# A change to a kernel

A Trainium2 kernel in raw Bass. Each change is traced through the code before it is run; then its result is given, and at the end why.

## The inputs

The reference program's inputs, by name, type and shape:

~~~text
x: float32 [32, 56, 128]
ctx_1024: float32 [32, 1500, 128]
L0_attn_Wq: float32 [128, 128]
L0_attn_Wk: float32 [128, 128]
L0_attn_Wv: float32 [128, 128]
L0_attn_Wa: float32 [128, 16]
L0_attn_Wg: float32 [128, 128]
L0_attn_Wo: float32 [128, 128]
L0_attn_A_log: float32 [16]
L0_attn_dt_bias: float32 [16]
L0_attn_rms_w: float32 [8]
L0_xattn_Wq: float32 [128, 128]
L0_xattn_bq: float32 [128]
L0_xattn_Wk: float32 [128, 128]
L0_xattn_bk: float32 [128]
L0_xattn_Wv: float32 [128, 128]
L0_xattn_bv: float32 [128]
L0_ffn_Wr: float32 [8, 128]
L0_ffn_Wg: float32 [8, 512, 128]
L0_ffn_Wu: float32 [8, 512, 128]
L0_ffn_Wd: float32 [8, 128, 512]
L1_attn_wq: float32 [128, 128]
L1_attn_wk: float32 [128, 128]
L1_attn_wv: float32 [128, 128]
L1_attn_wo: float32 [128, 128]
L1_xattn_Wq: float32 [128, 128]
L1_xattn_bq: float32 [128]
L1_xattn_Wk: float32 [128, 128]
L1_xattn_bk: float32 [128]
L1_xattn_Wv: float32 [128, 128]
L1_xattn_bv: float32 [128]
L1_xattn_Wo: float32 [128, 128]
L1_xattn_bo: float32 [128]
L1_ffn_router_w: float32 [128, 8]
L1_ffn_w1: float32 [8, 128, 512]
L1_ffn_b1: float32 [8, 512]
L1_ffn_w2: float32 [8, 512, 128]
L1_ffn_b2: float32 [8, 128]
L1_ffn_sw1: float32 [128, 512]
L1_ffn_sb1: float32 [512]
L1_ffn_sw2: float32 [512, 128]
L1_ffn_sb2: float32 [128]
~~~

## The kernel

This version passes the check below. Parts that the changes do not touch are left out, as marked.

~~~python
from contextlib import ExitStack
import numpy as np
import concourse.bass as bass
from concourse import mybir
F32 = mybir.dt.float32
F32R = mybir.dt.float32r
ALU = mybir.AluOpType
ACT = mybir.ActivationFunctionType
AX_X = mybir.AxisListType.X
B, L, D = 32, 56, 128
NT = B * L
S = 1500
H, DH = 16, 8
G, HG = 4, 4
# ... lines 15 to 17 left out
ST, SW = 12, S // 12
SB = 500
E, F = 8, 512
# ... lines 21 to 77 left out
    def inc(self, instruction):
        instruction.then_inc(self.sem, 1)
    def wait(self, engine, slot, k=None):
        k = self.per if k is None else k
        engine.wait_ge(self.sem, slot * self.per + (self.credit * self.per + k))
def give(engine, *flows):
    for f in flows:
        engine.sem_inc(f.sem, f.credit * f.per)
def rolled(engine, n, slot, lag=None, slot2=None):
# ... lines 87 to 112 left out
class Shared:
    def semaphore(self, name):
        self.semaphores.append(self.nc.alloc_semaphore(name=name))
        return self.semaphores[-1]
def normalize(g, tag):
    nc = g.nc
    with ExitStack() as ctx:
        sem = lambda n: g.semaphore(f"{tag}_{n}")
        sq = ctx.enter_context(nc.sbuf_tensor(f"{tag}_sq", [128, NT], F32))
        sd = ctx.enter_context(nc.sbuf_tensor(f"{tag}_sd", [128, NT], F32))
        centred, squared, var_done, logged, rooted, normed = (
# ... lines 124 to 155 left out
def setup(g):
    nc = g.nc
    with ExitStack() as ctx:
        stream_in, filled = g.semaphore("stream_in"), g.semaphore("filled")
# ... lines 160 to 191 left out
def retention(g):
    nc, c_ = g.nc, g.c
    with ExitStack() as ctx:
        sem = lambda n: g.semaphore(f"ret_{n}")
        sb = lambda n, s, t=F32: ctx.enter_context(nc.sbuf_tensor(f"ret_{n}", s, t))
# ... lines 197 to 199 left out
        ot = sb("ot", [128, NT])
# ... lines 201 to 203 left out
        projected, squared, summed, rooted, scaled, v_made = (
            sem(n) for n in ("projected", "squared", "summed", "rooted", "scaled", "v_made"))
        a_done, v_step, s_step, sums_begun = sem("a_done"), sem("v_step"), sem("s_step"), sem("sums_begun")
        limited, logged, cleared = sem("limited"), sem("logged"), sem("cleared")
# ... lines 208 to 306 left out
        flow = lambda n, per=1: Flow(sem(n), per)
        v_all = sem("v_all")
        parted, spreadq, dmade, v_copied, d_out, exped, scored, weighed, pved, own = (
# ... lines 310 to 331 left out
                            mm = nc.tensor.matmul(g.ps[:, 4 + k, 0:CW], c_["after"], dm[u][:, 8 * k:8 * k + 8, :], start=False, stop=True)
# ... lines 333 to 401 left out
        with nc.Block() as block:
# ... lines 403 to 426 left out
            def _(dve):
                for c in range(CH):
                    dve.wait_ge(rooted2, c + 1)
                    nc.vector.tensor_tensor(chunk(ot, c), chunk(ot, c), chunk(sq2, c), ALU.mult).then_inc(normed2, 1)
                    dve.wait_ge(normed2, c + 1)
                    dve.wait_ge(gated, c + 1)
                    nc.vector.scalar_tensor_tensor(out=chunk(ot, c), in0=chunk(ot, c), scalar=g.w["rms_w"][:, 0:1], in1=chunk(gt, c),
                                                   op0=ALU.mult, op1=ALU.mult).then_inc(gmul, 1)
# ... lines 435 to 438 left out
def project_back(g, tag, weight, source, bias=None):
    nc = g.nc
    with ExitStack() as ctx:
        projected, added = (g.semaphore(f"{tag}_{n}") for n in ("projected", "added"))
# ... lines 443 to 458 left out
def context_attention(g):
    nc, c_ = g.nc, g.c
    scale = 1.0 / float(np.float32(D) ** 0.5)
    with ExitStack() as ctx:
        sem = lambda n: g.semaphore(f"ctx_{n}")
        flow = lambda n, per=1: Flow(sem(n), per)
        sb = lambda n, s, t=F32: ctx.enter_context(nc.sbuf_tensor(f"ctx_{n}", s, t))
        qq = sb("qq", [128, 2, NT])
        zt = sb("zt", [128, NT])
        q_out, q_done, k_out, k_done = sem("q_out"), sem("q_done"), sem("k_out"), sem("k_done")
        with nc.Block() as block:
            @block.tensor
            def _(pe):
                for c in range(CH):
                    nc.tensor.matmul(g.bank(c)[:, 0:CW], g.w["XWq"][:], chunk(g.xn, c), start=True, stop=True).then_inc(q_out, 1)
                for c in range(CH):
                    pe.wait_ge(q_done, c + 1)
                    nc.tensor.matmul(g.bank(4 + c)[:, 0:CW], g.w["XWkT"][:], chunk(qq[:, 0, :], c), start=True, stop=True).then_inc(k_out, 1)
# ... lines 477 to 483 left out
            def _(act):
                for c in range(CH):
                    act.wait_ge(k_out, c + 1)
                    nc.scalar.copy(chunk(qq[:, 1, :], c), g.bank(4 + c)[:, 0:CW]).then_inc(k_done, 1)
# ... lines 488 to 490 left out
        ct = sb("ct", [128, 3, SB])
# ... lines 492 to 497 left out
        parted, turned, c_copied, scored, peaked, exped, inverted, p_turned, p_copied, pved, divided, z_turned, z_copied = (
# ... lines 499 to 501 left out
        with nc.Block() as block:
# ... lines 503 to 513 left out
            def _(pe):
# ... lines 515 to 518 left out
                def turn_weights(p, u):
                    exped.wait(pe, p)
# ... lines 521 to 526 left out
                def weigh(p, w):
                    z_copied.wait(pe, p - 1)
                    for n in range(3):
                        p_copied.wait(pe, p, n + 1)
                        for t in range(4 * n, 4 * n + 4):
                            for k in range(2):
                                mm = nc.tensor.matmul(g.bank(7)[64 * k:64 * k + L, SUMS], pt[:, t, 64 * k:64 * k + L], cx[w][k][:, t, :],
                                                      start=(t == 0), stop=(t == ST - 1), skip_group_check=True)
                    pved.inc(mm)
                def slot(p, w, f):
# ... lines 537 to 551 left out
                    exped.wait(pe, p - 1)
# ... lines 553 to 569 left out
            def _(act):
                give(act, c_copied, exped)
                def straighten(p, u):
                    if not isinstance(p, int) or p >= 2:
                        scored.wait(act, p - 2)
                    act.dma_start(cd[u][:], g.d["ctxT"][p * 2].rearrange("p (n s) -> p n s", n=3)).then_inc(straight[u], 16)
                def exponentials(p, u):
                    peaked.wait(act, p)
                    p_turned.wait(act, p - 2)
                    inverted.wait(act, p - 2)
                    exped.inc(nc.scalar.activation(pr[u][:].rearrange("p (n s) -> p n s", n=3), g.ps[:, 4:7, 0:SB], ACT.Exp,
                                                   bias=small[:, u, 2:3], scale=scale, accum_out=small[:, u, 3:4]))
                def slot(p, w, f):
                    straighten(p, w % 2)
                    if not (isinstance(p, int) and p == 0):
                        exponentials(p - 1, (w - 1) % 2)
                        scored.wait(act, p - 1)
# ... lines 587 to 592 left out
            def _(dve):
# ... lines 594 to 599 left out
                def copy_weights(p, u):
                    exped.wait(dve, p)
# ... lines 602 to 608 left out
                def divide(p, u):
                    pved.wait(dve, p)
                    inverted.wait(dve, p)
                    z_turned.wait(dve, p - 1)
                    divided.inc(v.tensor_scalar(z[:], g.bank(7)[:, SUMS], small[:, u, 4:5], None, ALU.mult))
                def peaks(p, u):
                    scored.wait(dve, p)
                    exped.wait(dve, p - 2)
                    c = g.bank(6)[:, SB + 4:SB + 5]
                    peaked.inc(v.tensor_reduce(small[:, u, 0:1], g.ps[:, 4:7, 0:SB], mybir.AxisListType.XY, ALU.max))
                    peaked.wait(dve, p, 1)
                    peaked.inc(v.tensor_tensor(small[:, u, 1:2], small[:, u, 0:1], c, ALU.add))
                    peaked.wait(dve, p, 2)
                    peaked.inc(v.tensor_scalar(small[:, u, 2:3], c, small[:, u, 1:2], scale, ALU.subtract, ALU.mult))
                def slot(p, w, f):
                    u = w % 2
                    scored.wait(dve, p - 2)
# ... lines 626 to 636 left out
                divide(PAIRS - 1, 1)
                copy_sums(PAIRS - 1)
                z_copied.wait(dve, PAIRS - 1)
        project_back(g, "ctxo", g.w["XWv"][:], zt[:], g.w["Xbv"][:, 0:1])
class Ahead:
    def __init__(self, g, ctx, tag, n, fetch):
        nc = g.nc
# ... lines 644 to 649 stand in the diff
        self.xh, self.xl = sb("xh", [128, NT], F32R), sb("xl", [128, NT], F32R)
        self.loaded = [sem(f"loaded{u}") for u in range(2)]
        self.x_high, self.x_low, self.rounding, self.kept = sem("x_high"), sem("x_low"), sem("rounding"), sem("kept")
        self.w_high, self.w_low = Flow(sem("w_high"), n), Flow(sem("w_low"), n)
    def load(self, sp, e, u):
# ... lines 655 to 665 left out
        self.w_low.inc(pool.tensor_tensor(self.wl[u][:, k, :], self.raw[u][:, k, :], self.wh[u][:, k, :].bitcast(F32), ALU.subtract))
def choose(g, tag, router, ahead, capacity=None):
    nc, c_ = g.nc, g.c
    with ExitStack() as ctx:
        sem = lambda n: g.semaphore(f"{tag}_{n}")
# ... lines 671 to 676 stand in the diff
        rank = spread(c_["rank"], 1, TT)
        tiles = lambda k: g.bank(k)[:, 0:TT * E].rearrange("p (t e) -> p t e", e=E)
        with nc.Block() as block:
            @block.tensor
            def _(pe):
                for t in range(TT):
                    mm = nc.tensor.matmul(g.bank(0)[:, t * E:t * E + E], g.xn[:, t * 128:t * 128 + 128], router, start=True, stop=True)
# ... lines 684 to 695 left out
            def _(pool):
                give(pool, ahead.w_high, ahead.w_low)
                for c in range(CH):
                    pool.wait_ge(ahead.x_high, c + 1)
                    nc.gpsimd.tensor_tensor(chunk(ahead.xl, c), chunk(g.xn, c), chunk(ahead.xh, c).bitcast(F32), ALU.subtract).then_inc(ahead.x_low, 1)
                for k in range(ahead.n):
                    ahead.high(nc.gpsimd, 0, 0, 0, k)
                    ahead.low(nc.gpsimd, 0, 0, k)
                pool.wait_ge(ahead.x_low, CH)
            @block.scalar
            def _(act):
                for c in range(CH):
                    nc.scalar.copy(chunk(ahead.xh, c), chunk(g.xn, c)).then_inc(ahead.x_high, 1)
                act.wait_ge(centred, 1)
                nc.scalar.activation(sc[:], tmp[:], ACT.Exp).then_inc(exped, 1)
# ... lines 711 to 723 stand in the diff
                v = nc.vector
                def step(instruction):
                    count[0] += 1
                    instruction.then_inc(stepped, 1)
                    dve.wait_ge(stepped, count[0])
                dve.wait_ge(logits_out, 1)
                step(v.tensor_reduce(row[:, 0, :], tiles(0), AX_X, ALU.max))
                v.tensor_tensor(tmp[:], tiles(0), wide(0), ALU.subtract).then_inc(centred, 1)
                dve.wait_ge(exped, 1)
# ... lines 733 to 773 left out
                v.tensor_tensor(w1[:], w1[:], wide(5), ALU.mult).then_inc(ready, 1)
def experts_relu(g, ahead):
# ... lines 776 to 778 left out
    with ExitStack() as ctx:
        sem = lambda n: g.semaphore(f"ffn_{n}")
        flow = lambda n, per=1: Flow(sem(n), per)
        sb = lambda n, s, t=F32: ctx.enter_context(nc.sbuf_tensor(f"ffn_{n}", s, t))
# ... lines 783 to 794 left out
        with nc.Block() as block:
            @block.sync
            def _(sp):
                def slot(e, u, h):
# ... lines 799 to 801 left out
                    if not later(e):
                        sp.wait_ge(ahead.kept, 16)
                    sp.dma_start(cb[u][:], spread(g.ct9_dram[e], 0, 128)).then_inc(weights[u], 16)
                rolled(sp, E, slot)
            @block.gpsimd
            def _(pool):
# ... lines 808 to 829 left out
                added.wait(pool, E - 1)
# ... lines 831 to 875 left out
            def _(dve):
# ... lines 877 to 882 left out
                def weigh(e, u, h, c):
                    down_out.wait(dve, e, FT * c + FT)
                    added.wait(dve, *((e, c) if c else (e - 1, CH)))
                    if c == 0:
                        dve.wait_ge(weights[u], 16 * h + 16)
                    weighted.inc(v.tensor_tensor(ow[:], g.bank(c)[:, 0:CW], chunk(cb[u], c), ALU.mult))
# ... lines 889 to 905 left out
def experts0(g):
    with ExitStack() as ctx:
# ... lines 908 to 912 left out
        ahead = Ahead(g, ctx, "ffn", 3, fetch)
        choose(g, "top0", g.w["FWrT"][:], ahead)
        experts_relu(g, ahead)
def causal_attention(g):
    nc, c_ = g.nc, g.c
    scale = DH ** -0.5
    with ExitStack() as ctx:
        sem = lambda n: g.semaphore(f"rot_{n}")
        flow = lambda n, per=1: Flow(sem(n), per, 4 if n in ("centred", "divided") else 2)
        sb = lambda n, s, t=F32: ctx.enter_context(nc.sbuf_tensor(f"rot_{n}", s, t))
        qt, va = sb("qt", [128, NT]), sb("va", [128, B, D])
        kt, ot = sb("kt", [128, NT]), sb("ot", [128, NT])
# ... lines 925 to 930 left out
        with nc.Block() as block:
# ... lines 932 to 951 left out
            def _(pool):
                nc.gpsimd.tensor_copy(unit[:], c_["ident"]).then_inc(laid, 1)
                nc.gpsimd.tensor_copy(hidden4[:].rearrange("p (h i) -> p h i", h=HG), spread(c_["hide"], 1, HG)).then_inc(laid, 1)
# ... lines 955 to 960 left out
            def _(act):
                for n in range(8):
                    act.wait_ge(v_made, n + 1)
                    nc.scalar.copy(va[:, 4 * n:4 * n + 4, :], g.bank(4 + n % 4)[:, 0:4 * D].rearrange("p (b d) -> p b d", d=D)).then_inc(v_kept, 1)
                act.wait_ge(v_kept, 8)
            @block.vector
            def _(dve):
                n = 0
                for c in range(CH):
                    for to in (qt[:], kt[:]):
# ... lines 971 to 974 left out
                        nc.vector.tensor_tensor(wide(turned[:, 1, :]), wide(g.bank(2 * (n % 2) + 1)[:, 0:CW]), by("sin"), ALU.mult).then_inc(half, 1)
# ... lines 976 to 984 left out
        parted, spreadk, v_copied, scored, peaked, centred, exped, summed, divided, p_turned, p_copied, pved, own = (
# ... lines 986 to 990 left out
        with nc.Block() as block:
            @block.gpsimd
            def _(pool):
                give(pool, spreadk, divided)
                def slot(p, u, w, scores, weights, sums, outputs):
                    if scores:
                        scored.wait(pool, p - 2)
                        k = kt[:, bass.ds(p * (2 * L), 2 * L)].rearrange("p (k i) -> p k i", k=2)
                        spreadk.inc(nc.gpsimd.tensor_tensor(kb[u][:], spread(k, 2, HG), head_mask4(c_, 2), ALU.mult))
                    if sums:
                        q, v = p - 2, (w + 2) % 4
                        summed.wait(pool, q)
# ... lines 1003 to 1006 left out
            def _(pe):
                give(pe, scored, p_turned, pved)
                def slot(p, u, w, scores, weights, sums, outputs):
# ... lines 1010 to 1020 left out
                    if outputs:
                        q = p - 3
                        p_copied.wait(pe, q)
                        v_copied.wait(pe, q)
                        own.wait(pe, q - 1)
# ... lines 1026 to 1046 left out
            def _(act):
                give(act, parted, v_copied, exped, p_copied, even_out)
                def slot(p, u, w, scores, weights, sums, outputs):
                    if scores:
                        scored.wait(act, p - 2)
# ... lines 1052 to 1068 left out
                    if outputs:
                        q = p - 3
                        pved.wait(act, q)
                        own.wait(act, q - 2)
# ... lines 1073 to 1075 left out
            def _(dve):
                give(dve, peaked, centred, summed, own)
                def slot(p, u, w, scores, weights, sums, outputs):
                    by_head = g.ps[:, 0:G, 0:HG * L].rearrange("p n (h i) -> p n h i", i=L)
                    if scores:
                        scored.wait(dve, p)
                        centred.wait(dve, p - 4)
                        peaked.inc(nc.vector.tensor_reduce(st[:, w, 0, :].rearrange("p (n h) -> p n h", n=G), by_head, AX_X, ALU.max))
                        peaked.wait(dve, p)
# ... lines 1085 to 1087 left out
                    if weights:
                        q = p - 1
                        exped.wait(dve, q)
# ... lines 1091 to 1093 left out
                        summed.wait(dve, q, 1)
                        summed.inc(nc.vector.reciprocal(st[:, v, 2, :], st[:, v, 1, :]))
                    if outputs:
# ... lines 1097 to 1099 left out
                        own.inc(nc.vector.tensor_tensor(ot[:, bass.ds(q * (2 * L), 2 * L)], g.bank(7)[:, 0:2 * L], even[1 - u][:], ALU.add))
                staged4(dve, PAIRS, slot)
                own.wait(dve, PAIRS - 1)
        project_back(g, "roto", g.w["RwoT"][:], ot[:])
def head_attention(g):
    nc, c_ = g.nc, g.c
    scale = DH ** -0.5
    QW = HG * L
# ... lines 1108 to 1115 stand in the diff
        flow = lambda n, per=1: Flow(sem(n), per)
        sb = lambda n, s, t=F32: ctx.enter_context(nc.sbuf_tensor(f"hat_{n}", s, t))
        ct = [sb(f"ct{u}", [128, S]) for u in range(2)]
        kf, kl = sb("kf", [128, S]), sb("kl", [128, S], F32R)
        kh = [sb(f"kh{u}", [128, S], F32R) for u in range(2)]
        qm = [sb(f"qm{u}", [128, H, L], F32R) for u in range(2)]
        k3 = [sb(f"k3{u}", [128, G, S], F32R) for u in range(2)]
# ... lines 1123 to 1144 stand in the diff
                def spread_queries():
                    for n, part in enumerate((g.xn, g.xn, ql)):
                        if n == 0:
                            sp.wait_ge(q_full, CH)
                        if n == 2:
# ... lines 1150 to 1152 left out
                def slot(p, u, h, keys, maxima, sums):
                    if keys:
                        v_out.wait(sp, p - 2)
                        k_out.wait(sp, p - 2)
                        sp.dma_start(ct[u][:], g.d["ctxT"][p]).then_inc(loaded[u], 16)
                    if isinstance(p, int) and p == 1:
                        spread_queries()
                    if maxima:
                        q = p - 1
                        k_high.wait(sp, q)
                        k_low.wait(sp, q)
                        scored.wait(sp, q - 2)
                        for n, part in enumerate((kh[1 - u], kl, kh[1 - u])):
                            for j in range(G):
                                sp.dma_start(k3[1 - u][32 * n:32 * n + 32, j, :].bitcast(F32), part[32 * j:32 * j + 32, :].bitcast(F32)).then_inc(placed[1 - u], 16)
                staged(sp, B, slot)
            @block.tensor
            def _(pe):
                give(pe, v_out, peak_out, top_out, k_out, scored, summed, sum_out)
                for c in range(CH):
# ... lines 1173 to 1179 stand in the diff
                    if place not in PLACES[i]:
                        return
                    m = BEFORE[i] + PLACES[i].index(place)
                    r, c = peak_of(m)
                    if m == 0:
                        qm_made.wait(pe, q)
                    if r == 0:
                        k_high.wait(pe, q, c + 1)
                    peaked.wait(pe, *((q, m - 1) if m >= 2 else (q - 1, PEAKS)))
                    if m == 1:
                        shifted.wait(pe, q - 1)
                    peak_out.inc(nc.tensor.matmul(g.bank(PK + m % 2)[:, 0:SB], qm[u][:].rearrange("p h i -> p (h i)")[:, r * 128:r * 128 + 128],
                                                  kh[u][:, c * SB:(c + 1) * SB], start=True, stop=True))
                def weigh(q, u, t):
                    exped.wait(pe, q, t + 1)
                    if t == 0:
                        picked.wait(pe, q - 1)
                        v_copied.wait(pe, q)
                    for n, w in ((0, 3), (3, 1)):
# ... lines 1199 to 1205 stand in the diff
                    exped.wait(pe, *((q, t - 1) if t >= 2 else (q - 1, ST - 1 + t)))
                    for j in range(G):
                        mm = nc.tensor.matmul(g.bank(2 * (t % 2) + j // 2)[0:SW, (j % 2) * QW:(j % 2 + 1) * QW],
                                              k3[u][:, j, t * SW:(t + 1) * SW], q3[u][:, j, :], start=True, stop=True)
                    scored.inc(mm)
# ... lines 1211 to 1216 stand in the diff
                        mm = nc.tensor.matmul(g.bank(MISC)[0:SW, (i % 4) * D:(i % 4 + 1) * D], ct[u][:, i * SW:(i + 1) * SW],
                                              g.w["HWvT"][:], start=True, stop=True)
                    v_out.inc(mm)
                def some_keys(p, u, h, n):
# ... lines 1221 to 1272 stand in the diff
                    for n in range(2):
                        mm = nc.tensor.matmul(g.bank(c)[:, 0:CW], g.w[f"HWo{n}"][:], chunk(ot[:, n, :], c), start=(n == 0), stop=(n == 1))
# ... lines 1275 to 1310 stand in the diff
                pool.wait_ge(q_full, CH)
                def slot(p, u, h, keys, maxima, sums):
                    if maxima:
                        q = p - 1
                        if isinstance(p, int) and p == 1:
                            pool.wait_ge(q_in, 12 * 16)
                        scored.wait(pool, q - 2)
# ... lines 1318 to 1321 left out
                    if keys:
                        peak_out.wait(pool, p - 2)
                        qm_made.inc(nc.gpsimd.tensor_tensor(qm[u][:], spread(g.xn[:, bass.ds(p * L, L)], 1, H), spread(c_["head_of"], 2, L), ALU.mult))
                        if not isinstance(p, int) or p >= 1:
                            pool.wait_ge(placed[1 - u], 12 * 16 * (h + u))
                        for n in range(3):
                            cols = slice(n * SB, (n + 1) * SB)
                            k_high.wait(pool, p, n + 1)
                            k_full.wait(pool, p, n + 1)
# ... lines 1331 to 1333 left out
            def _(dve):
# ... lines 1335 to 1342 left out
                v.memset(g.bank(PV), 0.0).then_inc(filled, 1)
                for u in range(2):
                    v.memset(q3[u][96:128].bitcast(F32), 0.0).then_inc(filled, 1)
                    v.memset(vs[u][:, :, :, DH:V9], 1.0).then_inc(filled, 1)
                    v.memset(k3[u][96:128].bitcast(F32), 1.0).then_inc(filled, 1)
                def pick(q):
                    summed.wait(dve, q)
                    picked.wait(dve, q - 1)
                    own.inc(v.tensor_tensor(om[:], g.bank(PV)[:, 0:3 * L].rearrange("p (h i) -> p h i", h=3),
                                            spread(c_["head_of_three"], 2, L), ALU.mult))
                    own.wait(dve, q)
                    normed.wait(dve, q - 1)
                    picked.inc(v.tensor_reduce(on[:, 0, :], om[:].rearrange("p h i -> p i h"), AX_X, ALU.add))
                    picked.inc(v.tensor_copy(on[:, 1, :], g.bank(PV)[:, 3 * L:4 * L]))
# ... lines 1357 to 1387 stand in the diff
                            dve.wait_ge(filled, 7)
                        shifted.inc(v.tensor_tensor(q3[1 - u][96:96 + ROWS].rearrange("p g c -> p (g c)").rearrange("p (r x) -> p r x", r=ROWS),
# ... lines 1390 to 1395 stand in the diff
                for c in range(CH):
                    for n in range(2):
                        t = v.tensor_scalar(chunk(ot[:, n, :], c), chunk(ot[:, n, :], c), g.w["Hbv2"][:, n:n + 1], None, ALU.add)
                    t.then_inc(biased, 1)
                for c in range(CH):
# ... lines 1401 to 1422 left out
def experts_silu(g, ahead):
# ... lines 1424 to 1427 left out
    with ExitStack() as ctx:
        sem = lambda n: g.semaphore(f"moe_{n}")
        flow = lambda n, per=1: Flow(sem(n), per)
        sb = lambda n, s, t=F32: ctx.enter_context(nc.sbuf_tensor(f"moe_{n}", s, t))
# ... lines 1432 to 1445 left out
        with nc.Block() as block:
            @block.sync
            def _(sp):
                sp.wait_ge(tenthed, 1)
                sp.dma_start(g.ct9_dram[E:N], tenth[:]).then_inc(ahead.kept, 16)
                def slot(e, u, h):
# ... lines 1452 to 1455 left out
                    if isinstance(e, int) and e == 0:
                        sp.wait_ge(ahead.kept, 32)
                    sp.dma_start(cb[u][:], spread(g.ct9_dram[e], 0, 128)).then_inc(weights[u], 16)
# ... lines 1459 to 1521 left out
            def _(dve):
# ... lines 1523 to 1529 left out
                def weigh(e, u, h, c):
                    down_out.wait(dve, e, FT * c + FT)
                    added.wait(dve, *((e, c) if c else (e - 1, CH)))
                    if c == 0:
                        dve.wait_ge(weights[u], 32 * h + 32)
                    weighted.inc(v.scalar_tensor_tensor(out=ow[:], in0=g.bank(c)[:, 0:CW], scalar=b1[u][:, FT:FT + 1], in1=chunk(cb[u], c),
                                                        op0=ALU.add, op1=ALU.mult))
                    weighted.wait(dve, e, c + 1)
                    added.inc(v.tensor_tensor(chunk(g.xt, c), chunk(g.xt, c), ow[:], ALU.add))
# ... lines 1539 to 1550 left out
def experts1(g):
    with ExitStack() as ctx:
# ... lines 1553 to 1556 left out
        ahead = Ahead(g, ctx, "moe", 2, fetch)
# ... lines 1558 to 1594 left out
def decoder(nc, d, out, upto=99):
    g = Shared()
    g.nc, g.d, g.small = nc, d, list(SMALL)
    with ExitStack() as ctx:
        g.semaphores = []
        sb = lambda n, s, t=F32: ctx.enter_context(nc.sbuf_tensor(n, s, t))
        g.xt, g.xn = sb("xt", [128, NT]), sb("xn", [128, NT])
        _, at = constants()
        g.consts = sb("constants", [128, sum(w for _, w in at.values())])
        g.c = {k: g.consts[:, a:a + w] for k, (a, w) in at.items()}
        g.w = {n: sb(f"w_{n}", list(d[n].shape)) for n in g.small}
# ... lines 1606 to 1612 stand in the diff
                  (normalize, "n3"), (experts0,), (normalize, "n4"), (causal_attention,),
                  (normalize, "n5"), (head_attention,), (normalize, "n6"), (experts1,)]
        for f, *a in (stages[:upto] if isinstance(upto, int) else stages[upto[0]:upto[1]]):
            f(g, *a)
            if len(g.semaphores) > 70:
# ... lines 1618 to 1637 left out
~~~

## The check

Each version is built for the chip and then run in the instruction-level simulator with its race detector on. The run must end, and the outputs must be finite and agree with the reference within bounds. A version can fail by a data race, a semaphore race, a deadlock, NaN or inf, wrong values, a read of memory that it has not written, or a refusal by the build. The simulator fills memory that was never written with NaN and refuses most reads of bytes that still belong to an earlier tile.

## Change 1, to the kernel above

~~~diff
--- before.py
+++ after.py
@@ -644,6 +644,7 @@
         sem = lambda name: g.semaphore(f"{tag}_{name}")
         sb = lambda name, s, t=F32: ctx.enter_context(nc.sbuf_tensor(f"{tag}_{name}", s, t))
         self.n, self.fetch = n, fetch
+        self.ct = sb("ct", [E, NT])
         self.raw = [sb(f"raw{u}", [128, n, F]) for u in range(2)]
         self.wh = [sb(f"wh{u}", [128, n, F], F32R) for u in range(2)]
         self.wl = [sb(f"wl{u}", [128, n, F], F32R) for u in range(2)]
@@ -671,6 +672,7 @@
         sb = lambda n: ctx.enter_context(nc.sbuf_tensor(f"{tag}_{n}", [128, TT, E], F32))
         sc, hot1, hot2, rest, tmp, w1, w2, pos1, pos2, scan = (sb(n) for n in ("sc", "hot1", "hot2", "rest", "tmp", "w1", "w2", "pos1", "pos2", "scan"))
         row = ctx.enter_context(nc.sbuf_tensor(f"{tag}_row", [128, 8, TT], F32))
+        ct = ahead.ct
         logits_out, centred, exped, stepped, counted, ready, weights_out, copied = (
             sem(n) for n in ("logits_out", "centred", "exped", "stepped", "counted", "ready", "weights_out", "copied"))
         wide = lambda r: spread(row[:, r, :], 2, E)
@@ -711,13 +713,13 @@
                 act.wait_ge(weights_out, 1)
                 for k in range(4):
                     n = min(4, TT - 4 * k) * 128
-                    nc.scalar.copy(g.ct[:, k * 512:k * 512 + n], g.bank(5 + k if k < 3 else 0)[0:E, 0:n]).then_inc(copied, 1)
+                    nc.scalar.copy(ct[:, k * 512:k * 512 + n], g.bank(5 + k if k < 3 else 0)[0:E, 0:n]).then_inc(copied, 1)
                 act.wait_ge(copied, 4)
             @block.sync
             def _(sp):
                 ahead.load(sp, 0, 0)
                 sp.wait_ge(copied, 4)
-                sp.dma_start(g.ct9_dram[0:E], g.ct[:]).then_inc(ahead.kept, 16)
+                sp.dma_start(g.ct9_dram[0:E], ct[:]).then_inc(ahead.kept, 16)
             @block.vector
             def _(dve):
                 count = [0]
@@ -1108,8 +1110,8 @@
     V9 = DH + 1
     ROWS = H * L // 128
     PEAKS = ROWS * 3
-    IT = ST // 2
-    PLACES = [(0, 1, 2, 3), (1, 2, 3), (0, 1, 2, 3), (1, 2, 3), (0, 1, 2, 3), (0, 1, 2)]
+    IT = ST // 4
+    PLACES = [(0, 2, 3, 4, 5, 6, 7, 8), (0, 1, 2, 3, 4, 5, 6, 7), (0, 1, 2, 3, 4)]
     BEFORE = [sum(len(a) for a in PLACES[:i]) for i in range(IT)]
     with ExitStack() as ctx:
         sem = lambda n: g.semaphore(f"hat_{n}")
@@ -1123,22 +1125,22 @@
         q3 = [sb(f"q3{u}", [128, G, QW], F32R) for u in range(2)]
         qs = sb("qs", [96, G, NT])
         vs = [sb(f"vs{u}", [SW, ST, H, V9]) for u in range(2)]
-        pb = [sb(f"pb{k}", [SW, H * L]) for k in range(4)]
-        tops, top = sb("tops", [128, ROWS, 3]), sb("top", [128, ROWS])
-        om, on, rc = sb("om", [128, 3, L]), sb("on", [128, 2, L]), sb("rc", [128, 2, L])
+        pb = [sb(f"pb{k}", [SW, H * L]) for k in range(6)]
+        tops, top_ = sb("tops", [128, ROWS, 3]), sb("top", [128, ROWS])
+        om, on, rc = sb("om", [128, 3, L]), sb("on", [128, 2, L]), sb("rc", [128, 2 * L])
         ot = sb("ot", [128, 2, NT])
         loaded, placed = ([sem(f"{n}{u}") for u in range(2)] for n in ("loaded", "placed"))
         (qm_made, k_full, v_out, v_copied, q_spread, peak_out, peaked, topped, top_out, shifted, k_out, k_high, k_low,
-         scored, exped, summed, own, picked, sum_out, inverted, normed) = (flow(n, k) for n, k in (
+         scored, exped, summed, own, picked, sum_out, logged, inverted, normed) = (flow(n, k) for n, k in (
             ("qm_made", 1), ("k_full", 3), ("v_out", 3), ("v_copied", 3), ("q_spread", 1), ("peak_out", PEAKS), ("peaked", PEAKS),
             ("topped", 1), ("top_out", 1), ("shifted", 1), ("k_out", 3), ("k_high", 3), ("k_low", 3),
-            ("scored", ST), ("exped", ST), ("summed", ST), ("own", 1), ("picked", 2), ("sum_out", 1), ("inverted", 1), ("normed", 1)))
+            ("scored", ST), ("exped", ST), ("summed", ST), ("own", 1), ("picked", 2), ("sum_out", 1), ("logged", 1), ("inverted", 1), ("normed", 1)))
         projected, filled, added, biased = sem("projected"), sem("filled"), sem("added"), sem("biased")
         q_out, q_full, q_high, q_low, q_in = (sem(n) for n in ("q_out", "q_full", "q_high", "q_low", "q_in"))
         MISC, PV, PK, LAST = 7, 6, 4, 5
         qh, ql = ot[:, 0, :].bitcast(F32R), ot[:, 1, :]
         peak_of = lambda m: (m % ROWS, m // ROWS)
-        from_third = lambda p: not isinstance(p, int) or p >= 3
+        reached = lambda p, n: not isinstance(p, int) or p >= n
         with nc.Block() as block:
             @block.sync
             def _(sp):
@@ -1173,7 +1175,7 @@
                     nc.tensor.matmul(g.bank(c)[:, 0:CW], g.w["HWqT"][:], chunk(g.xn, c), start=True, stop=True).then_inc(q_out, 1)
                 def sum_weights(q):
                     picked.wait(pe, q)
-                    inverted.wait(pe, q - 1)
+                    logged.wait(pe, q - 1)
                     nc.tensor.matmul(g.bank(MISC)[:, 0:L], c_["spread_sum"], on[:, 0, :], start=True, stop=True)
                     sum_out.inc(nc.tensor.matmul(g.bank(MISC)[:, L:2 * L], c_["spread_sum4"], on[:, 1, :], start=True, stop=True))
                 def peak(q, u, i, place):
@@ -1199,7 +1201,7 @@
                         for j in range(G):
                             mm = nc.tensor.matmul(g.bank(PV)[32 * j:32 * j + V9 * w, n * L:(n + w) * L],
                                                   vs[u][:, t, HG * j + n:HG * j + n + w, :].rearrange("p h e -> p (h e)"),
-                                                  pb[t % 4][:, (HG * j + n) * L:(HG * j + n + w) * L],
+                                                  pb[t % 6][:, (HG * j + n) * L:(HG * j + n + w) * L],
                                                   start=(t == 0 and n == 0), stop=(t == ST - 1), skip_group_check=True)
                     summed.inc(mm)
                 def score(q, u, t):
@@ -1211,6 +1213,7 @@
                 def values(q, u, n):
                     if n == 0:
                         k_full.wait(pe, q)
+                        logged.wait(pe, q - 3)
                     else:
                         v_copied.wait(pe, q, n)
                     for i in range(4 * n, 4 * n + 4):
@@ -1221,52 +1224,63 @@
                     if n == 0:
                         pe.wait_ge(loaded[u], 16 * h + 16)
                         v_copied.wait(pe, p - 1)
-                        inverted.wait(pe, p - 3)
                     else:
                         k_full.wait(pe, p, n)
                     k_out.inc(nc.tensor.matmul(g.bank(MISC)[:, 0:SB], g.w["HWkT"][:], ct[u][:, n * SB:(n + 1) * SB], start=True, stop=True))
                 def slot(p, u, h, keys, maxima, sums):
                     for i in range(IT):
-                        if maxima:
-                            peak(p - 1, 1 - u, i, 0)
-                        if sums:
-                            if i == 0:
-                                if isinstance(p, int) and p == 2:
-                                    pe.wait_ge(filled, 7)
-                                q_spread.wait(pe, p - 2)
-                                shifted.wait(pe, p - 2)
-                                pe.wait_ge(placed[u], 12 * 16 * h)
-                            score(p - 2, u, 2 * i)
-                        if maxima:
-                            peak(p - 1, 1 - u, i, 1)
-                        if sums:
-                            score(p - 2, u, 2 * i + 1)
-                        if maxima:
-                            peak(p - 1, 1 - u, i, 2)
-                            if i < 3:
-                                values(p - 1, 1 - u, i)
-                        if keys and i >= 3 and i < IT - 1:
-                            some_keys(p, u, h, i - 3)
-                        if maxima:
-                            peak(p - 1, 1 - u, i, 3)
+                        def top(place):
+                            if maxima:
+                                peak(p - 1, 1 - u, i, place)
+                        def key_tile(t):
+                            if sums:
+                                score(p - 2, u, t)
+                        top(0)
+                        if sums and i == 0:
+                            if isinstance(p, int) and p == 2:
+                                pe.wait_ge(filled, 7)
+                            q_spread.wait(pe, p - 2)
+                            shifted.wait(pe, p - 2)
+                            pe.wait_ge(placed[u], 12 * 16 * h)
+                        key_tile(4 * i)
+                        top(1)
+                        if i == 0 and reached(p, 4):
+                            if keys:
+                                k_full.wait(pe, p - 1)
+                            sum_weights(p - 4)
+                        if i == 1 and maxima:
+                            values(p - 1, 1 - u, 2)
+                        if i == 2 and keys:
+                            some_keys(p, u, h, 1)
+                        top(2)
+                        key_tile(4 * i + 1)
+                        top(3)
+                        top(4)
                         if sums and i >= 1:
-                            weigh(p - 2, u, 2 * i - 2)
-                            weigh(p - 2, u, 2 * i - 1)
-                        elif sums and from_third(p):
-                            weigh(p - 3, 1 - u, ST - 2)
-                            weigh(p - 3, 1 - u, ST - 1)
+                            for t in range(4 * i - 4, 4 * i):
+                                weigh(p - 2, u, t)
+                        elif sums and reached(p, 3):
+                            for t in range(ST - 4, ST):
+                                weigh(p - 3, 1 - u, t)
                         if maxima and i == IT - 1:
                             topped.wait(pe, p - 1)
-                            top_out.inc(nc.tensor.matmul(g.bank(LAST)[96:96 + ROWS, 0:128], top[:], c_["minus_ident"], start=True, stop=True))
-                        if keys and i == IT - 1:
-                            some_keys(p, u, h, i - 3)
-                        if i == 2 and sums and from_third(p):
-                            if maxima:
-                                v_copied.wait(pe, p - 1)
-                            sum_weights(p - 3)
+                            top_out.inc(nc.tensor.matmul(g.bank(LAST)[96:96 + ROWS, 0:128], top_[:], c_["minus_ident"], start=True, stop=True))
+                        top(5)
+                        key_tile(4 * i + 2)
+                        top(6)
+                        if i == 0 and maxima:
+                            values(p - 1, 1 - u, 0)
+                        if i >= 1 and keys:
+                            some_keys(p, u, h, 2 * i - 2)
+                        top(7)
+                        key_tile(4 * i + 3)
+                        top(8)
+                        if i == 0 and maxima:
+                            values(p - 1, 1 - u, 1)
                 staged(pe, B, slot)
-                weigh(B - 1, 1, ST - 2)
-                weigh(B - 1, 1, ST - 1)
+                for t in range(ST - 4, ST):
+                    weigh(B - 1, 1, t)
+                sum_weights(B - 2)
                 sum_weights(B - 1)
                 pe.wait_ge(biased, CH)
                 for c in range(CH):
@@ -1275,36 +1289,60 @@
                     mm.then_inc(projected, 1)
             @block.scalar
             def _(act):
-                give(act, v_copied, k_full, k_high, exped)
+                give(act, v_copied, k_full, k_high, exped, logged, inverted)
                 for c in range(CH):
                     act.wait_ge(q_full, c + 1)
                     nc.scalar.copy(chunk(qh, c), chunk(g.xn, c)).then_inc(q_high, 1)
+                def invert(q):
+                    sum_out.wait(act, q)
+                    normed.wait(act, q - 1)
+                    logged.inc(nc.scalar.activation(rc[:], g.bank(MISC)[:, 0:2 * L], ACT.Ln))
+                    logged.wait(act, q)
+                    inverted.inc(nc.scalar.activation(rc[:], rc[:], ACT.Exp, scale=-1.0))
+                def exponential(q, t):
+                    scored.wait(act, q, t + 1)
+                    summed.wait(act, *((q, t - 5) if t >= 6 else (q - 1, ST - 5 + t)))
+                    exped.inc(nc.scalar.activation(pb[t % 6][:].rearrange("p (n i) -> p n i", n=2), g.ps[0:SW, 2 * (t % 2):2 * (t % 2) + 2, 0:2 * QW],
+                                                   ACT.Exp, scale=scale))
+                def copy_values(q, u, n):
+                    v_out.wait(act, q, n + 1)
+                    if n == 0:
+                        summed.wait(act, q - 2)
+                    v_copied.inc(nc.scalar.copy(vs[u][:, 4 * n:4 * n + 4, :, 0:DH],
+                                                g.bank(MISC)[0:SW, :].rearrange("p (t h e) -> p t h e", t=4, e=DH)))
+                def copy_keys(p, u, h, n):
+                    if n == 0:
+                        peak_out.wait(act, p - 2)
+                        if reached(p, 2):
+                            act.wait_ge(placed[u], 12 * 16 * h)
+                    k_out.wait(act, p, n + 1)
+                    k_high.inc(nc.scalar.activation(kh[u][:, n * SB:(n + 1) * SB], g.bank(MISC)[:, 0:SB], ACT.Identity, bias=g.w["Hbk"][:, 0:1]))
+                    k_low.wait(act, p - 1, n + 1)
+                    k_full.inc(nc.scalar.activation(kf[:, n * SB:(n + 1) * SB], g.bank(MISC)[:, 0:SB], ACT.Identity, bias=g.w["Hbk"][:, 0:1]))
                 def slot(p, u, h, keys, maxima, sums):
                     for i in range(IT):
                         if sums:
-                            q = p - 2
-                            for t in (2 * i, 2 * i + 1):
-                                scored.wait(act, q, t + 1)
-                                summed.wait(act, *((q, t - 3) if t >= 4 else (q - 1, ST - 3 + t)))
-                                exped.inc(nc.scalar.activation(pb[t % 4][:].rearrange("p (n i) -> p n i", n=2), g.ps[0:SW, 2 * (t % 2):2 * (t % 2) + 2, 0:2 * QW],
-                                                               ACT.Exp, scale=scale))
-                        if maxima and i < 3:
-                            v_out.wait(act, p - 1, i + 1)
-                            if i == 0:
-                                summed.wait(act, p - 3)
-                            v_copied.inc(nc.scalar.copy(vs[1 - u][:, 4 * i:4 * i + 4, :, 0:DH],
-                                                        g.bank(MISC)[0:SW, :].rearrange("p (t h e) -> p t h e", t=4, e=DH)))
-                        if keys and i >= 3:
-                            n = i - 3
-                            if n == 0:
-                                peak_out.wait(act, p - 2)
-                                if not isinstance(p, int) or p >= 2:
-                                    act.wait_ge(placed[u], 12 * 16 * h)
-                            k_out.wait(act, p, n + 1)
-                            k_high.inc(nc.scalar.activation(kh[u][:, n * SB:(n + 1) * SB], g.bank(MISC)[:, 0:SB], ACT.Identity, bias=g.w["Hbk"][:, 0:1]))
-                            k_low.wait(act, p - 1, n + 1)
-                            k_full.inc(nc.scalar.activation(kf[:, n * SB:(n + 1) * SB], g.bank(MISC)[:, 0:SB], ACT.Identity, bias=g.w["Hbk"][:, 0:1]))
+                            exponential(p - 2, 4 * i)
+                        if i == 0 and reached(p, 4):
+                            invert(p - 4)
+                        if i == 1 and maxima:
+                            copy_values(p - 1, 1 - u, 2)
+                        if i == 2 and keys:
+                            copy_keys(p, u, h, 1)
+                        if sums:
+                            exponential(p - 2, 4 * i + 1)
+                            exponential(p - 2, 4 * i + 2)
+                        if i == 0 and maxima:
+                            copy_values(p - 1, 1 - u, 0)
+                        if i >= 1 and keys:
+                            copy_keys(p, u, h, 2 * i - 2)
+                        if sums:
+                            exponential(p - 2, 4 * i + 3)
+                        if i == 0 and maxima:
+                            copy_values(p - 1, 1 - u, 1)
                 staged(act, B, slot)
+                invert(B - 2)
+                invert(B - 1)
             @block.gpsimd
             def _(pool):
                 give(pool, q_spread, qm_made, k_low)
@@ -1357,31 +1395,33 @@
                 def divide(q):
                     if isinstance(q, int) and q == 0:
                         dve.wait_ge(q_in, 12 * 16)
-                    sum_out.wait(dve, q)
-                    inverted.inc(v.reciprocal(rc[:], g.bank(MISC)[:, 0:2 * L].rearrange("p (n i) -> p n i", n=2)))
                     inverted.wait(dve, q)
-                    normed.inc(v.tensor_tensor(ot[:, :, bass.ds(q * L, L)], on[:], rc[:], ALU.mult))
-                give(dve, peaked, topped, shifted, own, picked, inverted, normed)
+                    normed.inc(v.tensor_tensor(ot[:, :, bass.ds(q * L, L)], on[:], rc[:].rearrange("p (n i) -> p n i", n=2), ALU.mult))
+                give(dve, peaked, topped, shifted, own, picked, normed)
                 def slot(p, u, h, keys, maxima, sums):
                     for i in range(IT):
-                        if sums and from_third(p):
-                            if i == 1:
-                                pick(p - 3)
-                            if i == 3:
-                                divide(p - 3)
                         if maxima:
                             q = p - 1
                             for m in range(BEFORE[i], BEFORE[i] + len(PLACES[i])):
+                                if m == 3 and reached(p, 4):
+                                    divide(p - 4)
+                                if m == 4 and reached(p, 3):
+                                    pick(p - 3)
                                 peak_out.wait(dve, q, m + 1)
                                 if m == 0:
                                     topped.wait(dve, q - 1)
                                 r, n = peak_of(m)
                                 peaked.inc(v.tensor_reduce(tops[:, r, n:n + 1], g.bank(PK + m % 2)[:, 0:SB], AX_X, ALU.max))
+                    if not maxima:
+                        if reached(p, 4):
+                            divide(p - 4)
+                        if sums:
+                            pick(p - 3)
                     if maxima:
                         q = p - 1
                         peaked.wait(dve, q)
                         top_out.wait(dve, q - 1)
-                        topped.inc(v.tensor_reduce(top[:], tops[:], AX_X, ALU.max))
+                        topped.inc(v.tensor_reduce(top_[:], tops[:], AX_X, ALU.max))
                         top_out.wait(dve, q)
                         scored.wait(dve, q - 2)
                         if isinstance(q, int) and q <= 1:
@@ -1390,6 +1430,7 @@
                                                     spread(g.bank(LAST)[96:96 + ROWS, 0:128], 1, ROWS),
                                                     spread(c_["own_chunk"][96:96 + ROWS, 0:ROWS], 2, 128), ALU.mult))
                 staged(dve, B, slot)
+                divide(B - 2)
                 pick(B - 1)
                 divide(B - 1)
                 normed.wait(dve, B - 1)
@@ -1606,7 +1647,6 @@
         g.eps_ln, g.eps_rms, g.eps_alpha = sb("eps_ln", [128, 1]), sb("eps_rms", [128, 1]), sb("eps_alpha", [128, 1])
         g.ps = ctx.enter_context(nc.psum_tensor("banks", [128, 8, 512], F32))
         g.bank = lambda k: g.ps[:, k, :]
-        g.ct = sb("ct", [E, NT])
         g.ct9_dram = nc.dram_tensor("all_expert_weights", [E + 1, NT], F32).ap()
         setup(g)
         stages = [(normalize, "n1"), (finish_weights,), (retention,), (normalize, "n2"), (context_attention,),
~~~

### Trace

1. Hunks in order.
 - `Ahead` gains `self.ct` [8, 1792].
 - `choose` writes it and DMAs from it instead of `g.ct`.
 - `IT` goes from 6 to 3, with a new `PLACES`.
 - `pb` goes from 4 to 6 buffers; `top` becomes `top_`; `rc` is flat [128, 112]; flow `logged` is added.
 - PE: `sum_weights` waits on `logged`; `pb[t % 6]`; `values` waits on `logged`; `some_keys` loses a wait; `slot` is rewritten over banks 0-7.
 - ACT: new `invert` with Ln and Exp; `slot` is reordered.
 - DVE: `divide` loses the reciprocal; divide and pick move to m == 3 and m == 4.
 - `decoder` drops `g.ct`.

2. `ct`: does every printed reader have a writer? `nc.scalar.copy(ct[:, ...]).then_inc(copied, 1)` runs four times, and `sp.wait_ge(copied, 4)` precedes the DMA. Both callers build an `Ahead` before `choose`. Any use of `g.ct` in omitted lines cannot be seen. In the head stage, space loses 7168 bytes of `g.ct` and gains two `pb` of 16*56*4 = 3584 bytes each, so the sum is level.

3. Peak counts: ROWS = 16*56/128 = 7, PEAKS = 21. `PLACES` lengths are 8 + 8 + 5 = 21 and `BEFORE` = 0, 8, 16. All places lie in 0..8 and ascend, so m ascends. `topped.wait(pe, p - 1)` at i = 2 follows top(4), which is m = 20. All peaks are issued by then, so DVE can reach `topped`.

4. `pb` ring: exp t reuses the buffer of t-6. For t = 6, `summed` (q, 1) means weigh 0 is complete. For t = 0, (q-1, 7) means weigh 6; for t = 5, (q-1, 12) means weigh 11. These counts are exact.
 Can they lock? In slot p, PE issues score 0 and 1, then weigh(p-3, 8..11), then score 2. Exp 2 needs (q-1, 9), which is already issued. In i = 1, score 5 needs `exped` 4, and weigh 0..3 needs `exped` up to 4, given by exp 3 of i = 0. Exp 6 needs weigh 0, issued before score 6. In i = 2, score 8 needs exps 0..6, score 11 needs exp 9, and exp 9 needs weigh 3. No cycle forms.

5. Sums chain, middle trip p = 10. DVE divide(6) at m = 3 waits `inverted` 6. ACT invert(6) waits `sum_out` 6, and PE sum_weights(6) waits `picked` 6, done in slot 9. Then pick(7) at m = 4 waits `summed` 7; PE issues weigh(7, 8..11) after top(4), which is m = 3. Peak m = 3 needs only `peaked` 2, so PE passes. The `on` buffer is overwritten by pick(7) only after divide(6), which follows sum_out(6). `rc` is rewritten only after `normed` q-1. The Exp waits on `logged` q before reading the Ln result.

6. Tail: p = 33 has only sums. PE does sum_weights(29), then 30 and 31. ACT inverts 29, 30, 31. DVE does divide(29), pick(30), divide(30), pick(31), divide(31). The counts match.

7. Bank MISC = 7, PE order per slot: sum_weights(p-4), values 0, values 1, values 2, keys 0, keys 1, keys 2. ACT reads in the same order. Within a slot:
 - values 0 waits `k_full` (q) and `logged` (q-3 = p-4), which covers the invert.
 - values 1 and 2 wait `v_copied` n.
 - keys 0 waits `v_copied` p-1; keys 1 and 2 wait `k_full` n.
 
 Across slots, sum_weights must wait for the read of keys 2 of the slot before:
 `if keys: k_full.wait(pe, p - 1)` and then `sum_weights(p - 4)`.
 For p = 4..31 the wait stands.

8. At p = 32, keys is false, since `ctxT[p]` has 32 entries, while maxima and sums hold. `reached(32, 4)` is true, so sum_weights(28) writes bank 7 columns 0..111 with no `k_full` wait. The last user was some_keys(31, 2) in slot 31. Its readers are ACT's two activations of `g.bank(MISC)[:, 0:SB]` in copy_keys(31, 2), giving `k_high` and `k_full`. Does another wait order them first?

9. PE's waits between some_keys(31, 2) and sum_weights(28):
 - score(29, 11): `exped` (29, 10), exp 9.
 - peak(31, m = 0): `qm_made` 31, `k_high` (31, 1), `peaked` (30, 21). Only the first key chunk is covered.
 - `q_spread` 30, `shifted` 30 and `placed` for q = 30. SP issues the latter after `k_high` 30, `k_low` 30 and `scored` 28. `shifted` follows `top_out` 30, which PE issued before some_keys(31, 2).
 - score(30, 0): `exped` (29, ST - 1 = 11), which is exps 0..10.
 - `picked` 28 and `logged` 27, both from early in slot 31.
 
 ACT's order in i = 2 is exp 8, copy_keys 1, exps 9 and 10, copy_keys 2, exp 11. Reaching `exped` 11 proves exp 10 complete, and copy_keys(31, 2) comes after exp 10. Only count 12 would prove it, and score(30, 1), which asks for that, comes after sum_weights.

10. Pool could help indirectly: `qm_made` 31 is incremented before Pool's `k_high.wait(pool, p, n + 1)` loop, so it proves nothing on chunk 2. `q_spread` 30 comes earlier still. PE therefore has no path from copy_keys(31, 2). The PSUM page of the Trainium skill says that TensorE writing and ScalarE reading one bank and quadrant at once is a collision, and the bytes overlap as well.

11. At p = 33, is the same missing wait harmful? The last reader is copy_values(31, 2) in slot 32, i = 1, before exps 5 and 6. score(31, 0) waits for exp 10 of q = 30, and ScalarE is strict FIFO, so that trip is ordered. At the tail, `logged` q-1 covers sum_weights(30) and (31).

12. Weighing: the deadlock suspicions close, counts agree, and space is level. What remains is one unordered pair at p = 32: the sum_weights(28) write of bank 7 against the ACT read of the last key chunk. The `keys` guard drops the wait one slot too early. DMA time behind `placed` may often separate them, but nothing orders them, so a race report is expected before any wrong value.

Verdict before the run: it fails with a data race (chance of passing: 13 in 100).

### Result

The version failed with a data race.

~~~text
PsumBankConflict: PSUM bank conflict (core 0): PE WRITE(banks) and the earlier Activation READ(banks) both use PSUM bank 7, partitions 0-31, and nothing orders them: the earlier instruction is Activation instruction #1191 and engine PE is only synchronized with Activation instructions through #1189.
Prior Instruction I-8851 : ACT Activation wait:S[hat_k_low]>=R[Activation_tmp_8744] out=[dt.float32@hat_kf_set+1000:[[1500, 128], [1, 500]]] in=[dt.float32@banks_set+3584:[[4096, 128], [1, 500]], dt.float32@w_Hbk_set:[[1, 128], [1, 1]], 1, 0] func=ActivationFunctionType.Identity  update:S[hat_k_full]++1
Current Instruction I-7993 :  PE Matmult wait:S[hat_logged]>=30 out=[dt.float32@banks_set+3584:[[4096, 128], [1, 56]]] in=[dt.float32@hat_on_set:[[112, 128], [1, 56]], dt.float32@constants_set+1391:[[1783, 128], [1, 128]]] start_tensor_calc=True stop_tensor_calc=True tile_size=(128, 128) tile_position=(0, 0) 
~~~

## Trying a fix

Steps 8 and 9 found it: `hat_logged` >= 30 fits `sum_weights(28)` at p = 32. #1191 is `k_full`'s read in `copy_keys(31, 2)`; #1189 is exp 10. The `keys` guard drops the wait; `maxima` keeps it at p = 32 and omits it at p = 33.

~~~diff
--- before.py
+++ after.py
@@ -1246,5 +1246,5 @@
                         top(1)
                         if i == 0 and reached(p, 4):
-                            if keys:
+                            if maxima:
                                 k_full.wait(pe, p - 1)
                             sum_weights(p - 4)
~~~

At p = 32 the wait asks for all three `k_full` counts of slot 31, which ACT gives without needing `sum_weights(28)`, so no cycle arises. At p = 33 `maxima` is false, so no count for a missing slot 32 is awaited; exp 10 already orders the last value copy. No space changes. The remaining risk is a later fault near the tail, or wrong values from the Ln and Exp inverse, hidden by this race. Chance of passing: 87 in 100.

The patched version passed the check.

The run confirms that the race is gone and that no later fault stops the check; it was not run on a chip. The patch cures the fault and keeps the whole change. It only makes `sum_weights(28)` wait for `k_full` 31, which `values(31, 0)` awaits later in that slot anyway. Matching `hat_logged` >= 30 to q = 28 assumes a default credit of 2 in `Flow`, a left-out line. No other place needs mending.

## Why change 1 failed

The deciding rule, from the message and the PSUM page of the Trainium skill, is that two engines may not use one bank and quadrant unordered.

The old kernel put `v_copied.wait(pe, p - 1)` under `if maxima:` before the sums. The value copies of that slot follow the key copies of the slot before on ACT, a strict FIFO.

On a chip an overlap raises `PSUM_COLLISION` and can corrupt the read; whether it occurs depends on timing (not run).

The trace in hindsight. Steps 8 and 9 decided it, and both hold: `keys` false at p = 32, then PE's waits listed until only exps 0..10 were proven. The result bears out step 10, that no indirect path leads through Pool, whose `q_spread` lines are partly left out: the race detector found no order between the two instructions. Step 11's claim that p = 33 is ordered holds in the code (`exped` count 11 of q = 30 follows `copy_values(31, 2)`), and the patched version passes with no added wait there. Step 12's remark that DMA time behind `placed` may separate the pair is a guess, not run. Step 2 left unseen uses of `g.ct` open; the patched version shows that none breaks the check.

To carry over. When a change moves a PSUM write to an earlier point in a software-pipelined slot and guards its wait with a stage flag, check the first drain slot where that flag turns false. Unless another wait already orders the pair, as at p = 33, the wait must follow the flag of the slot that issued the last reader, here `keys` of p - 1, which is `maxima` of p.
